# Untuned task order, PE filler matmuls accumulated into the live output bank, rsqrt refinement on the Vector engine, and whole-tile column loads

A Trainium2 kernel in Tile, reviewed for correctness before it was run.

## The reference

~~~python
import numpy as np
import jax
import jax.numpy as jnp
def _softmax(x, axis=-1):
    return jax.nn.softmax(x, axis=axis)
def _gelu(x):
    return jax.nn.gelu(x, approximate=True)
def _silu(x):
    return jax.nn.silu(x)
def _sigmoid(x):
    return jax.nn.sigmoid(x)
def _layernorm(x, axis=-1, eps=1e-5):
    m = jnp.mean(x, axis=axis, keepdims=True)
    v = jnp.var(x, axis=axis, keepdims=True)
    return (x - m) / jnp.sqrt(v + eps)
def _scatter_add(tgt, idx, src, axis=0):
    return tgt.at[idx].add(src)
def _segment_sum(src, seg, n):
    return jax.ops.segment_sum(src, seg, n)
kernel_name = 'mk_adj_preln_d1_adj_64_b566e2'
def setup_inputs(seed: int = 0):
    np.random.seed(seed)
    _w = jnp.asarray
    def _rec_inputs():
        import jax
        import jax.numpy as jnp
        _gk = jax.random.key(seed)
        x = -9.806e-05 + 1 * jax.random.normal(jax.random.fold_in(_gk, 1), (4096, 64), jnp.float32)
        _w = (1.0 + jnp.arange(4096, dtype=jnp.float32)) ** -0.5
        _w = _w / _w.mean()
        _pij = jnp.clip(0.00390625 * _w[:, None] * _w[None, :], 0.0, 1.0)
        _a = jax.random.uniform(jax.random.fold_in(_gk, 2), (4096, 4096)) < _pij
        _af = _a.astype(jnp.float32)
        adj = _af
        return x, adj
    x, adj = _rec_inputs()
    def _L0_gnn_setup():
        import jax, jax.numpy as jnp
        import numpy as np
        N, D_IN, D_OUT = (8192, 64, 64)
        MAX_NEIGH = 100
        DECAY = 0.5
        key = jax.random.key(seed)
        k1, k2, k3, k4 = jax.random.split(key, 4)
        stdv = 1.0 / np.sqrt(D_OUT)
        inputs = {'input': jax.random.normal(k1, (N, D_IN), dtype=jnp.float32), 'adj': jax.random.randint(k2, (N, N), 0, 2).astype(jnp.float32), 'weight': jax.random.uniform(k3, (D_IN, D_OUT), minval=-stdv, maxval=stdv, dtype=jnp.float32), 'bias': jax.random.uniform(k4, (D_OUT,), minval=-stdv, maxval=stdv, dtype=jnp.float32)}
        return inputs
    _L0_gnn_all = _L0_gnn_setup()
    _L0_gnn_in = {k: v for k, v in _L0_gnn_all.items() if k in ('weight', 'bias', )}
    del _L0_gnn_all
    return {
        "x": x,
        "adj": adj,
        "L0_gnn_weight": _L0_gnn_in["weight"],
        "L0_gnn_bias": _L0_gnn_in["bias"],
    }
def reference(x, adj, L0_gnn_weight, L0_gnn_bias):
    import jax
    import jax.numpy as jnp
    def _L0_gnn_ref(input, adj, weight, bias):
        import jax, jax.numpy as jnp
        import numpy as np
        N, D_IN, D_OUT = (8192, 64, 64)
        MAX_NEIGH = 100
        DECAY = 0.5
        support = input @ weight
        mask = (adj != 0).astype(support.dtype)
        rank = jnp.cumsum(mask, axis=1)
        deg = rank[:, -1:]
        k = jnp.minimum(deg, float(MAX_NEIGH))
        pos = rank - (deg - k)
        w = mask * jnp.where(pos > 0, DECAY ** (k - pos), 0.0)
        out = w @ support + bias
        return out
    h = jnp.maximum(_layernorm(x, axis=-1), 0.0)
    x = x + _L0_gnn_ref(h, adj, L0_gnn_weight, L0_gnn_bias)
    return x
~~~

## The kernel before

This version passed the check below.

~~~python
from contextlib import ExitStack
import concourse.bass as bass
import concourse.tile as tile
from concourse import mybir
from concourse.masks import make_identity
from concourse._compat import with_exitstack
F32 = mybir.dt.float32
F32R = mybir.dt.float32r
BF16 = mybir.dt.bfloat16
F16 = mybir.dt.float16
I8 = mybir.dt.int8
I32 = mybir.dt.int32
U32 = mybir.dt.uint32
U8 = mybir.dt.uint8
AF = mybir.ActivationFunctionType
ALU = mybir.AluOpType
AX = mybir.AxisListType
PE_E, DVE_E, ACT_E, POOL_E = (nc_engine for nc_engine in (
    mybir.EngineType.PE, mybir.EngineType.DVE, mybir.EngineType.Activation, mybir.EngineType.Pool))
MAX_NEIGH = 100
EPS = 1e-5
OFF = 104
SUB = 32
UNIT = 2.0 ** -9
LN2 = 0.6931471805599453
UNITS = [("rows", ((t, 0, 4), (t + 1, 0, 4))) for t in range(0, 30, 2)] + [("columns", ((30, 0, 4), (31, 0, 2), (31, 2, 4)))]
SPANS = {"rows": 8, "columns": 2}
STEP = {0: 2}
U = len(UNITS)
PIECES = [(u, i) for u, (_, pieces) in enumerate(UNITS) for i in range(len(pieces))]
LOADS = []
for u, i in PIECES:
    t, g0, g1 = UNITS[u][1][i]
    step = STEP.get(t, g1 - g0)
    LOADS += [(u, i, k, k + step) for k in range(g0, g1, step)]
DRAINS = [(g, 0, 4, True) for g in range(7)] + [(7, 0, 2, True), (7, 2, 3, True), (7, 3, 4, False)]
STORES = [(0, 0, 16), (1, 0, 12), (1, 12, 14), (1, 14, 15), (1, 15, 16)]
NA, NM, NT, NW, NV, NB = 4, 4, 4, 2, 5, 2
DUE = {
    "fetch": [-686, -126],
    "load": [724, 583, 273, 792, 448, 655, 939, 650, 1013, 730, -119, 964, 1305, 584, 218, 814, 1129, 955, 149, 993, 40,
    765, 956, 78, 684, 958, 306, 922, 424, 450, 164, 71, 1115, 730],
    "load_rest": [-204],
    "turn": [359, 315, 260, 710, 487, 222, 133, -266],
    "turned": [-185, -335, 64, -727, -1045, -251, -968, -881],
    "center": [360, -58, 207, -35],
    "square": [-87, -1268, -175, 619],
    "relu": [-239, 514, 1391, -334],
    "spread": [-680, -580, -580, 15],
    "support": [21, 24, 95, 42],
    "scale": [861, -308, -468, -124],
    "root": [844],
    "power": [174],
    "constants": [-220, -1059],
    "order_of": [1056],
    "count": [1111],
    "counted": [10],
    "first": [-514, -397, -30, -113],
    "second": [-417, 143, 783, 704],
    "convert": [482, 1025, 204, 226, 727, 309, 981, 1114, 367, 687, 1132, 1067, 867, 1749, 1371, 1701, 256, 1583, 1540,
    856, 1257, 1456, 1412, 1612, 1915, 1541, 2485, 1819, 1871, 2184, 1807, 1638, 1616, 2086],
    "flip": [-114, 308, 291, 923, 674, -114, 690, 807, -100, 831, 543, 437, 630, 1887, 1255, 1800, 979, 1228, 961, 744,
    1153, 1971, 1323, 1552, 1990, 1126, 1724, 1289, 2088, 1984, 2223, 1296, 1905, 2123],
    "totals": [-3, 552, -46, 841, 433, 189, 81, 601, 415, -464, -591, 136, 611, 1280, 503, 1008, 578, 335, 987, 424,
    685, 602, 1305, -158, 1197, 1439, 1190, 839, 1469, 919, 1061, 1251, 1091],
    "split": [761, 727, 1045, 717, 751, 769, -156, 772, 17, 1132, 865, 862, 499, 667, 955, 987, 1510, 1187, 1234, 350,
    1194, 1337, 750, 878, 1289, 1830, 1061, 1369, 1498, 1532, 1176, 1109, 1727],
    "suffix": [183, 405, -150, 111, 631, -317, 930, 770, 128, 167, 1286, 587, 1533, 512, 1005, 852, 704, 676, 956, 1751,
    1680, 1362, 1491, 577, 1388, 1268, 1495, 1814, 1765, 1130, 1431, 1709, 2042],
    "clamp": [321, 347, 443, 415, 222, 598, 567, 424, 121, 506, 857, 749, 466, 653, 638, 701, 1299, 997, 674, -57, 972,
    1295, 1419, 477, 1910, 863, 1576, 1079, 584, 801, 1235, 1277, 1913],
    "place": [-25, 778, 16, 550, 117, -32, 40, -6, 92, 41, -143, 48, 468, -231, -158, 1140, 356, 68, 498, 801, 768,
    1322, 971, 1992, 893, 1057, 834, 1829, 1233, 1823, 1881, 1472, 1293],
    "weigh": [-539, -10, 974, 122, -11, -72, 83, 150, 27, 775, 317, 129, -832, -333, -51, 636, 535, 294, 532, 123, 180,
    378, 466, -70, 639, 222, 730, 838, 795, 370, 3, 64, 752, 536, 729, 774, 139, 88, 559, 654, 785, 582, 88, 787, 1053,
    118, 807, 706, 489, 825, 591, 69, 761, 655, 427, 704, 340, 743, -9, 457, 789, 281, 1115, 479, 792, 1172, 665, 313,
    1129, 1711, 790, 1140, 1070, 953, 1054, 509, 1453, 384, 1493, 842, 315, 782, 467, 940, 983, 1433, 1265, 954, 1411,
    876, 1666, 1502, 1255, 848, 803, 1220, 1400, 1237, 1021, 1867, 1311, 858, 1342, 1376, 1740, 1425, 1760, 1471, 2210,
    1505, 1441, 1561, 1791, 1838, 1656, 2274, 2036, 1458, 1383, 852, 799, 1464, 848, 1978, 1179, 1428, 1547, 1352, 796,
    2201, 1653, 1588],
    "aggregate": [405, 292, 97, 611, -155, 1241, -31, 842, 332, 334, 1114, 914, 1063, 882, 706, 826, 632, 748, 1116,
    423, 423, 679, 89, 819, 525, 722, 392, 807, 611, 1238, 1392, -269, 1280, 824, 135, 740, 1044, 980, 682, 959, 368,
    650, 826, 977, 447, 432, 945, 564, 860, 911, 943, 1550, 795, 1481, 1191, 503, 690, 693, 824, 516, 1094, 676, 1580,
    2035, 1092, 1330, 876, 1281, 1390, 1259, 1542, 2317, 1637, 1016, 1566, 1168, 1392, 1083, 962, 1526, 1048, 1123,
    1190, 1017, 661, 1207, 2606, 1891, 1494, 1205, 1663, 1458, 782, 2062, 1503, 2022, 1500, 2071, 2003, 1841, 1219,
    1977, 1613, 827, 1835, 2025, 1748, 1355, 1745, 1953, 2096, 2431, 899, 2009, 1570, 1701, 1819, 1985, 2681, 1641,
    1109, 2260, 2265, 2409, 2272, 1848, 924, 1875],
    "drain": [64, 247, 512, 1185, 1142, 1625, 1534, 1794, 1955, 2201],
    "turn_back": [1333, 1555, 2261, 2462, 2286, 2762, 2419, 1952, 2550, 2777],
    "finish": [403, 912, 821, 1212, 1760, 2467, 1688, 2395, 2803, 2383],
    "store": [10242, 11508, 11343, 11289, 10767],
}
WAIT = 250, 60, 150, 60, 0
PE, DVE, ACT, POOL, SP = range(5)
def width(u, i):
    _, g0, g1 = UNITS[u][1][i]
    return 64 * (g1 - g0)
def offset(u, i):
    return sum(width(u, k) // 2 for k in range(i))
def tasks():
    found = {}
    def task(f, args, engine, due, hold, lag, needs, pool=None):
        if f in DUE:
            due = DUE[f][sum(k[0] == f for k in found)] / 10
        found[f, *args] = f, args, engine, due, hold, lag, needs, pool
    at, when = 6.0, {}
    for u, i in PIECES:
        at += width(u, i) * 5 / 256
        when[u, i] = at
    for r in range(2):
        task("fetch", (r,), SP, 0.5, 0, 0, [])
    def tile_of(n):
        u, i = LOADS[n][:2]
        return UNITS[u][1][i][0]
    for n in range(len(LOADS)):
        task("load", (n,), SP, n, 0, 0, [("convert", m) for m in range(n) if tile_of(m) == tile_of(n) - NA])
    task("load_rest", (), SP, 4, 0, 0, [("load", 2)])
    for h in range(2):
        for t0 in range(0, 16, 4):
            task("turn", (h, t0), PE, 0, 430, 680, [("fetch", h)], ("v", ("turned", h, t0)))
            task("turned", (h, t0), ACT, 0, 480, 640, [("turn", h, t0)])
    for n in range(4):
        task("center", (n,), PE, 1, 860, 1060, [("turned", 1, 12)], ("v", ("relu", n)))
        task("square", (n,), ACT, 1, 480, 640, [("center", n)])
        task("relu", (n,), ACT, 2, 480, 640, [("square", n)])
    for n in range(4):
        task("spread", (n,), PE, 2, 850, 1050, [("square", n)])
    for n in range(4):
        task("support", (n,), PE, 15, 890, 1090, [("relu", n), ("power",)], ("v", ("scale", n)))
        task("scale", (n,), DVE, 10, 610, 730, [("support", n), ("power",)])
    task("root", (), DVE, 3, 480, 600, [("spread", 3)])
    task("power", (), POOL, 3, 2600, 2700, [("root",)])
    task("constants", (0,), DVE, 0, 600, 650, [])
    task("constants", (1,), DVE, 6, 1700, 1750, [])
    task("order_of", (), DVE, 1, 1200, 1250, [("constants", 0)])
    task("count", (), PE, 14, 180, 360, [("order_of",)], ("v", ("counted",)))
    task("counted", (), DVE, 14, 160, 250, [("count",)])
    for i in (0, 2, 1, 3):
        task("first", (i,), ACT, 15, 520, 650, [("scale", i % 2 * 2 + 1), ("support", 3)])
        task("second", (i,), DVE, 15, 610, 740, [("first", i)])
    for n, (u, i, k0, k1) in enumerate(LOADS):
        k = k1 - k0
        due = when[u, i]
        hold = 622 * k + 20
        task("convert", (n,), DVE, due, hold, hold + 170, [("load", n)], ("b", ("flip", n)))
        hold = 268 * k + (60 if UNITS[u][0] == "rows" else 120)
        o = PIECES.index((u, i))
        task("flip", (n,), DVE, due + 2, hold, hold + 120, [("convert", n)] + ([("place", *PIECES[o - NT])] if o >= NT else []))
    for u, i in PIECES:
        kind, pieces = UNITS[u]
        due, w = when[u, i] + 3, width(u, i)
        task("totals", (u, i), PE, due, 470 * w // 512 + 95, 470 * w // 512 + 315, [("flip", n) for n, part in enumerate(LOADS) if part[:2] == (u, i)], ("t", ("split", u, i)))
        task("split", (u, i), ACT, due + 0.5, 2 * w * 833 // 1000 + 50, 2 * w * 833 // 1000 + 190, [("totals", u, i)])
        hold = (650 if kind == "rows" else 350) * w // 256
        task("suffix", (u, i), PE, due + 1, hold, hold + 220, [("split", u, i)], ("t", ("clamp", u, i)))
        task("clamp", (u, i), DVE, due + 1.5, w * 1042 // 1000 + 125, w * 1042 // 1000 + 245, [("suffix", u, i), ("counted",)])
        hold = 750 if w == 256 else 650
        task("place", (u, i), PE, due + 2, hold, hold + 220, [("clamp", u, i), ("constants", 1)], ("v", *[("weigh", u, i, j) for j in range(4)]))
        for j in range(4):
            hold = 4 * w * 833 // 1000 + 52
            needs = [("place", u, i)] + ([("second", j) for j in range(4)] if u == 1 else [])
            task("weigh", (u, i, j), ACT, due + 3 + j, hold, hold + 140, needs, ("w", ("aggregate", u, 7)) if i == j == 0 else None)
    for u, (kind, pieces) in enumerate(UNITS):
        last = len(pieces) - 1
        for k in range(8):
            needs = [("weigh", u, last, 3), ("second", k % 4)] if kind == "rows" else [("weigh", u, last, k // 2), ("second", k // 2)]
            t = pieces[0][0]
            if k == 0 and t % 4 == 0 and t:
                needs += [("drain", d) for d in range(len(DRAINS)) if DRAINS[d][0] == t // 4 - 1]
            task("aggregate", (u, k), PE, when[u, last] + 8 + k, 480, 720, needs)
    for d, (g, i0, i1, on_act) in enumerate(DRAINS):
        u = max(u for u in range(U) if any(g * 4 + i0 <= t < g * 4 + i1 for t, _, _ in UNITS[u][1]))
        due = when[u, len(UNITS[u][1]) - 1] + 15
        k = i1 - i0
        task("drain", (d,), ACT if on_act else DVE, due, 107 * k + 130 if on_act else 134 * k + 125, 107 * k + 270 if on_act else 134 * k + 250, [("aggregate", u, 7)])
        task("turn_back", (d,), PE, due + 1, 109 * k, 109 * k + 230, [("drain", d)], ("t", ("finish", d)))
        task("finish", (d,), DVE, due + 1.5, 2 * (67 * k + 130), 2 * (67 * k + 130) + 60, [("turn_back", d)])
    for s, (r, t0, t1) in enumerate(STORES):
        ends = [d for d, (g, i0, i1, _) in enumerate(DRAINS) if r * 16 + t0 < g * 4 + i1 and g * 4 + i0 < r * 16 + t1]
        task("store", (s,), SP, 1000 + s, 0, 2000, [("finish", d) for d in ends] + [("load", len(LOADS) - 1)])
    return found
SIZES = {"v": NV, "t": NB, "b": NM, "w": NW}
FREE = 1200, 3400, 4000, 5500, 800
FULL = {"place"}
def dma_ns(f, args):
    if f == "fetch":
        return 1250
    u, _, k0, k1 = LOADS[args[0]]
    return (k1 - k0) * (1288 if UNITS[u][0] == "columns" else 1224 if k1 - k0 == 4 else 1247)
def plan():
    todo, kinds = tasks(), {}
    for key, (f, args, engine, *_) in todo.items():
        kinds.setdefault((engine, f), []).append(key)
    ready, free = {None: 0}, list(FREE)
    landed, taken, order = 0, {p: [] for p in SIZES}, []
    while kinds:
        heads = []
        for kind, keys in kinds.items():
            f, args, engine, due, hold, lag, needs, pool = todo[keys[0]]
            if pool:
                needs = needs + (taken[pool[0]] + list(pool[1:]))[:-SIZES[pool[0]]][-len(pool) + 1:]
            if all(r in ready for r in needs):
                heads.append((max([free[engine]] + [ready[r] for r in needs]), due, engine, kind))
        soon, _, engine, _ = min(heads)
        _, at, kind = min((due, at, kind) for at, due, e, kind in heads if e == engine and at <= soon + WAIT[engine])
        key = kinds[kind].pop(0)
        if not kinds[kind]:
            del kinds[kind]
        f, args, _, _, hold, lag, _, pool = todo[key]
        if pool:
            taken[pool[0]] += pool[1:]
        if f in ("load", "fetch"):
            lag = max(landed - at, 2450) + dma_ns(f, args)
            landed = at + lag
        if f in FULL:
            hold, lag = hold + 95, lag + 95
        ready[key] = at + lag + 60
        free[engine] = at + hold
        order.append((at, len(order), hold, engine == PE, f, args))
    return [o[:1] + o[2:] for o in sorted(order, key=lambda o: o[:2])]
@with_exitstack
def kernel_body(
    ctx: ExitStack,
    tc: tile.TileContext,
    x: bass.AP,
    adj: bass.AP,
    weight: bass.AP,
    bias: bass.AP,
    out: bass.AP,
):
    nc = tc.nc
    P = 128
    N, D = x.shape
    B = N // P
    E = 4
    H = 2
    HB = B // H
    RT = N // P
    HT = RT // H
    TG = 4
    W = TG * P
    const = ctx.enter_context(tc.tile_pool(name="const", bufs=1))
    setup = ctx.enter_context(tc.tile_pool(name="setup", bufs=1))
    apool = ctx.enter_context(tc.tile_pool(name="apool", bufs=NA))
    bpool = ctx.enter_context(tc.tile_pool(name="bpool", bufs=NM))
    mpool = ctx.enter_context(tc.tile_pool(name="mpool", bufs=NT))
    wpool = ctx.enter_context(tc.tile_pool(name="wpool", bufs=NW))
    dpool = ctx.enter_context(tc.tile_pool(name="dpool", bufs=1))
    bhpool = ctx.enter_context(tc.tile_pool(name="bhpool", bufs=2))
    opool = ctx.enter_context(tc.tile_pool(name="opool", bufs=1))
    ps_t = ctx.enter_context(tc.tile_pool(name="ps_t", bufs=NB, space=bass.MemoryType.PSUM))
    ps_v = ctx.enter_context(tc.tile_pool(name="ps_v", bufs=NV, space=bass.MemoryType.PSUM))
    ps_a = ctx.enter_context(tc.tile_pool(name="ps_a", bufs=1, space=bass.MemoryType.PSUM))
    adj_v = adj.rearrange("(r p t) n -> p r t n", r=H, t=HT)
    out_v = out.rearrange("(r p t) d -> p r t d", r=H, t=HT)
    xr_v = x.rearrange("(r p t) d -> p r t d", r=H, t=HT)
    quarters = adj.rearrange("(r g p t) (q n) -> r t q p g n", r=H, g=E, t=HT, q=E)
    early = wpool.tile([P, 16 * W], F32R, name="wk").bitcast(F32)
    xt = early[:, 2 * B * D:3 * B * D]
    xs = early[:, :B * D].rearrange("p (b d) -> p b d", d=D)
    rx = early[:, B * D:2 * B * D].rearrange("p (b i) -> p b i", i=P)
    tiles = {}
    xr = const.tile([P, H, HT, D], F32, name="xr")
    def load(n):
        u, i, k0, k1 = LOADS[n]
        kind, pieces = UNITS[u]
        t = pieces[i][0]
        if t not in tiles:
            tiles[t] = apool.tile([P, N], F32, tag="a_sb", name="a_sb")
        if kind == "rows":
            nc.sync.dma_start(tiles[t][:, k0 * N // 4:k1 * N // 4], adj_v[:, t // HT, t % HT, k0 * N // 4:k1 * N // 4])
        else:
            to = tiles[t].rearrange("(q p) (g n) -> q p g n", q=E, g=E)
            for q in range(E):
                nc.sync.dma_start(to[q, :, k0:k1, :], quarters[t // HT, t % HT, q, :, k0:k1, :])
    def fetch(r):
        nc.sync.dma_start(xr[:, r, :, :], xr_v[:, r, :, :])
    w2 = setup.tile([P, H, D], F32, name="w2")
    bias_sb = const.tile([P, 1], F32, name="bias_sb")
    def load_rest():
        nc.sync.dma_start(bias_sb[:D], bias.rearrange("(d o) -> d o", o=1))
    junk = setup.tile([P, 2 * P], BF16, name="junk")
    nc.vector.memset(junk, 0.0)
    nc.vector.memset(w2, 0.0)
    nc.vector.memset(bias_sb, 0.0)
    for h in range(H):
        nc.scalar.dma_start(w2[h * D:(h + 1) * D, h, :], weight)
    pi = setup.tile([P, 6], I32, name="pi")
    nc.gpsimd.iota(pi[:, 0:1], pattern=[[0, 1]], base=0, channel_multiplier=1)
    bits = setup.tile([P, 5], I32, name="bits")
    for i, b in enumerate((4, 96, 3, 31, 24)):
        nc.gpsimd.memset(bits[:, i:i + 1], b)
    thr = setup.tile([P, 4, SUB], F32, name="thr")
    quarter = setup.tile([P, 4, SUB], F32, name="quarter")
    near = const.tile([P, P], F16, name="near")
    rest, far = ({k: const.tile([P, P], F16, name=f"{n}_{k}") for k in ("rows", "columns")} for n in ("rest", "far"))
    past = const.tile([P, P], F16, name="past")
    excess = const.tile([P, 1], F32, name="excess")
    for to, step in ((thr, 1), (quarter, 0)):
        nc.gpsimd.memset(to, 4096.0)
        nc.gpsimd.iota(to[:, :, 4:20], pattern=[[32, 4], [step, 16]], base=0, channel_multiplier=0,
                       allow_small_or_imprecise_dtypes=True)
    idx = setup.tile([P, 2, 4, SUB], F32, name="idx")
    nc.gpsimd.iota(idx, pattern=[[8, 2], [1, 4], [0, SUB]], base=4, channel_multiplier=0, allow_small_or_imprecise_dtypes=True)
    base = 257 * OFF + 1088 * (OFF - SUB + 1)
    fours = setup.tile([P, 2, 4], F32, name="fours")
    nc.gpsimd.iota(fours[:, 0, :], pattern=[[1, 4]], base=20, channel_multiplier=0, allow_small_or_imprecise_dtypes=True)
    for i, c in enumerate((1088 * UNIT, 2.0 ** 23 * UNIT, base * UNIT // 1, base * UNIT % 1)):
        nc.gpsimd.memset(fours[:, 1, i:i + 1], c)
    lane = setup.tile([P, 4, SUB], F32, name="lane")
    nc.gpsimd.iota(lane, pattern=[[0, 4], [1, SUB]], base=0, channel_multiplier=0, allow_small_or_imprecise_dtypes=True)
    ident = const.tile([P, P], F32, name="ident")
    make_identity(nc, ident)
    less = setup.tile([P, H, D], F32, name="less")
    nc.vector.memset(less, 0.0)
    ones = setup.tile([P, H], F32, name="ones")
    nc.vector.memset(ones, 0.0)
    for h in range(H):
        nc.vector.memset(ones[h * D:(h + 1) * D, h:h + 1], 1.0)
    for h in range(H):
        q = slice(h * D, (h + 1) * D)
        nc.vector.tensor_scalar(less[q, h, :], ident[q, q], -1.0 / D, None, op0=ALU.add)
    tri = const.tile([P, P], F16, name="tri")
    nc.gpsimd.memset(tri, 1.0)
    nc.gpsimd.affine_select(out=tri, in_=tri, compare_op=ALU.is_gt, fill=0.0, base=0,
                            pattern=[[-1, P]], channel_multiplier=1)
    nc.gpsimd.affine_select(out=tri.rearrange("p (b l) -> p b l", l=SUB), in_=tri.rearrange("p (b l) -> p b l", l=SUB),
                            compare_op=ALU.is_ge, fill=0.0, base=SUB - 1, pattern=[[SUB, 4], [0, SUB]], channel_multiplier=-1)
    nc.gpsimd.affine_select(out=tri, in_=tri, compare_op=ALU.not_equal, fill=-float(OFF), base=0,
                            pattern=[[-1, P]], channel_multiplier=1)
    band = const.tile([P, 2 * SUB - 4], F16, name="band")
    nc.gpsimd.memset(band, 0.0)
    for q in range(4):
        nc.gpsimd.memset(band[q * SUB:(q + 1) * SUB, SUB - 4 + q:SUB - 3 + q], 257.0)
    over = setup.tile([P, 1], F16, name="over")
    nc.gpsimd.memset(over, -136.0)
    pf = setup.tile([P, 6], F32, name="pf")
    row = pf[:, 4:5]
    where = const.tile([P, 2, P], F16, name="where")
    one = setup.tile([P, 1], F32, name="one")
    used = setup.tile([P, 1], F32, name="used")
    def order_of():
        sub = setup.tile([P, 4], F32, name="sub")
        nc.vector.tensor_scalar(sub[:, 2:3], pf[:, 3:4], 32.0, 1.0, op0=ALU.mult, op1=ALU.add)
        nc.vector.tensor_scalar(sub[:, 3:4], sub[:, 2:3], 1.0, None, op0=ALU.add)
        nc.vector.scalar_tensor_tensor(sub[:, 0:1], pf[:, 1:2], 2.0, sub[:, 2:3], op0=ALU.mult, op1=ALU.add)
        nc.vector.scalar_tensor_tensor(sub[:, 0:1], pf[:, 2:3], 2.0 ** -5, sub[:, 0:1], op0=ALU.mult, op1=ALU.add)
        nc.vector.tensor_scalar(sub[:, 1:2], sub[:, 0:1], 4.0, None, op0=ALU.add)
        nc.vector.tensor_scalar(sub, sub, used, -1.0, op0=ALU.mult, op1=ALU.add)
        at, at4 = (t.rearrange("p j r -> p (j r)") for t in (thr, quarter))
        nc.vector.tensor_scalar(past, at4, sub[:, 2:3], None, op0=ALU.is_lt)
        nc.vector.tensor_scalar(rest["columns"], at, sub[:, 1:2], None, op0=ALU.is_lt)
        nc.vector.tensor_scalar(far["columns"], at4, sub[:, 3:4], None, op0=ALU.is_lt)
        nc.vector.scalar_tensor_tensor(near, at, sub[:, 0:1], rest["columns"], op0=ALU.is_lt, op1=ALU.subtract)
        for to in (rest, far):
            nc.vector.tensor_sub(to["rows"], to["columns"], past)
    def constants(n):
        if n == 0:
            nc.vector.tensor_tensor(pi[:, 1:], pi[:, 0:1].to_broadcast([P, 5]), bits, op=ALU.bitwise_and)
            nc.vector.tensor_copy(pf, pi)
            nc.vector.tensor_scalar(used, pf[:, 5:6], 8.0, None, op0=ALU.is_equal)
            nc.vector.tensor_scalar(one, row, 20.0, -1.0, op0=ALU.is_ge, op1=ALU.mult)
        elif n == 1:
            col = setup.tile([P, 5], F32, name="col")
            nc.vector.scalar_tensor_tensor(col[:, :4], fours[:, 0, :], row, fours[:, 1, :], op0=ALU.is_equal, op1=ALU.mult)
            nc.vector.reduce_sum(col[:, 4:5], col[:, 1:4], axis=AX.X)
            fixed = setup.tile([P, 4, SUB], F32, name="fixed")
            nc.vector.tensor_scalar(fixed, lane, col[:, 0:1], col[:, 4:5], op0=ALU.mult, op1=ALU.add)
            row4 = setup.tile([P, 1], F32, name="row4")
            nc.vector.tensor_scalar(row4, row, -4.0, None, op0=ALU.add)
            pick = setup.tile([P, 2, P], F32, name="pick")
            idx_v = idx.rearrange("p a j l -> p a (j l)")
            nc.vector.tensor_scalar(pick, idx_v, row, 2.0 ** -8, op0=ALU.is_equal, op1=ALU.mult)
            nc.vector.scalar_tensor_tensor(pick, idx_v, row4, pick, op0=ALU.is_equal, op1=ALU.add)
            nc.vector.scalar_tensor_tensor(where, pick, 256 * UNIT,
                                           fixed.rearrange("p j l -> p (j l)").unsqueeze(1).to_broadcast([P, 2, P]),
                                           op0=ALU.mult, op1=ALU.add)
    hr = const.tile([P, B, 2, D], F32R, name="hr")
    sq = xs.rearrange("p (b s) d -> p b (s d)", s=2)
    none = ps_a.tile([P, W], F32, tag="acc", name="none")
    def warm(n):
        for i in range(n):
            nc.tensor.matmul(none[:, :2 * P], junk[:, :P], junk, start=True, stop=True)
    pxs, ns = {}, {}
    def turn(h, t0):
        pv = pxs[h, t0] = ps_v.tile([P, P, 4], F32, tag="v", name="px")
        for t in range(4):
            nc.tensor.transpose(pv[:D, :, t], xr[:, h, t0 + t, :], ident)
    def turned(h, t0):
        to = xt.rearrange("d (p t) -> d p t", t=HT)[h * D:(h + 1) * D, :, t0:t0 + 4]
        nc.scalar.activation(to, pxs.pop((h, t0))[:D], AF.Copy)
    def center(n):
        pxs[n] = ps_v.tile([P, W], F32, tag="v", name="pc")
        nc.tensor.matmul(pxs[n], less.rearrange("p h d -> p (h d)"), xt[:, n * W:(n + 1) * W], start=True, stop=True)
    def square(n):
        nc.scalar.activation(sq[:, 4 * n:4 * n + 4, :], pxs[n].rearrange("p (b l) -> p b l", b=4), AF.Square, scale=D ** -0.5)
    def relu(n):
        nc.scalar.activation(rx[:, 4 * n:4 * n + 4, :], pxs.pop(n).rearrange("p (b l) -> p b l", b=4), AF.Relu)
    def spread(n):
        if n == 0:
            pxs["var"] = ps_a.tile([P, W], F32, tag="acc", name="pd")
        for b in range(4 * n, 4 * n + 4):
            nc.tensor.matmul(pxs["var"][:, H * b:H * (b + 1)], sq[:, b, :], ones, start=True, stop=True)
    def root():
        var, ns["y"], ns["t"] = (setup.tile([P, HB, H], F32, name=n) for n in ("var", "y", "t"))
        nc.vector.tensor_scalar(var, pxs.pop("var")[:, :HB * H].rearrange("p (b h) -> p b h", h=H), EPS, 2.0 ** -76, op0=ALU.add, op1=ALU.mult)
        nc.vector.tensor_scalar(ns["y"].bitcast(I32), var.bitcast(I32), 1, None, op0=ALU.logical_shift_right)
        nc.vector.tensor_scalar(ns["y"].bitcast(I32), ns["y"].bitcast(I32), -1.0, 1597463007.0, op0=ALU.mult, op1=ALU.add)
        ns["v"] = var
    def power():
        y, t, v = ns["y"], ns["t"], ns["v"]
        nc.gpsimd.tensor_scalar(v, v, -0.5, None, op0=ALU.mult)
        for i in range(3):
            nc.gpsimd.tensor_tensor(t, y, y, op=ALU.mult)
            nc.gpsimd.tensor_tensor(t, t, v, op=ALU.mult)
            nc.gpsimd.tensor_scalar(t, t, 1.5, None, op0=ALU.add)
            nc.gpsimd.tensor_tensor(y, y, t, op=ALU.mult)
    def support(n):
        pp = pxs["s", n] = ps_v.tile([P, 4, H, D], F32, tag="v", name="pp")
        for b in range(4):
            nc.tensor.matmul(pp[:, b, :, :], rx[:, 4 * n + b, :], w2.rearrange("p h d -> p (h d)"), start=True, stop=True)
    def scale(n):
        nc.vector.tensor_mul(xs.rearrange("p (h b) d -> p b h d", h=H)[:, 4 * n:4 * n + 4, :, :], pxs.pop(("s", n)),
                             ns["y"][:, 4 * n:4 * n + 4, :].unsqueeze(3).to_broadcast([P, 4, H, D]))
    def piece(i):
        return slice(i * HB // 2, (i + 1) * HB // 2)
    def first(i):
        nc.scalar.activation(hr[:, piece(i), 0, :], xs[:, piece(i), :], AF.Copy)
    def second(i):
        nc.vector.tensor_sub(hr[:, piece(i), 1, :], xs[:, piece(i), :], hr[:, piece(i), 0, :].bitcast(F32))
    def count():
        pxs["count"] = ps_v.tile([P, W], F32, tag="v", name="pn")
        nc.tensor.matmul(pxs["count"][:, :1], near, over, start=True, stop=True)
    def counted():
        nc.vector.tensor_scalar(excess, pxs.pop("count")[:, :1], one, None, op0=ALU.add)
    masks, words, wts, accs, pts, sums8, behind, vs = {}, {}, {}, {}, {}, {}, {}, {}
    def convert(n):
        u, i, k0, k1 = LOADS[n]
        t, k = UNITS[u][1][i][0], 2 * (k1 - k0)
        words[n] = bpool.tile([P, HT // 2 * P, E], U8, name="m8")
        m_v = words[n][:, :k * P, :].rearrange("p (k q) e -> p k e q", q=P)
        a_v = tiles[t][:, k0 * N // 4:k1 * N // 4].rearrange("p (k e q) -> p k e q", e=E, q=P)
        nc.vector.tensor_scalar(m_v, a_v, 0.0, 64.0, op0=ALU.not_equal, op1=ALU.add)
    def flip(n):
        u, i, k0, k1 = LOADS[n]
        kind, pieces = UNITS[u]
        k = 2 * (k1 - k0)
        if (u, i) not in masks:
            masks[u, i] = mpool.tile([P, 4, W // 2, 2], F16, name="mt")
        to = masks[u, i].rearrange("p c i e -> p c (i e)").bitcast(F32)[:, :, :width(u, i)]
        m_v = words.pop(n).rearrange("p q e -> p (q e)").bitcast(F32)[:, :k * P].rearrange("p (k c l) -> p k c l", c=4, l=SUB)
        if kind == "rows":
            nc.vector.transpose(to.rearrange("p c (h r) -> p h c r", r=SUB)[:, 2 * k0:2 * k1], m_v)
        else:
            to = to.rearrange("p c (h g r) -> p h g c r", h=2, r=SUB)
            g0 = pieces[i][1]
            for h in range(2):
                nc.vector.transpose(to[:, h, k0 - g0:k1 - g0], m_v[:, h::2])
    def totals(u, i):
        w = width(u, i)
        tot = pts[u, i, "n"] = ps_t.tile([P, W], F32, tag="t", name="tot")
        for a in range(2):
            for c in range(4):
                nc.tensor.matmul(tot[SUB * c:SUB * (c + 1), :w], band[:, SUB - 12 - 4 * a:2 * SUB - 12 - 4 * a],
                                 masks[u, i][:, c, :w, a], start=(a == 0), stop=(a == 1), skip_group_check=True)
    def split(u, i):
        w = width(u, i)
        sums8[u, i] = dpool.tile([P, 2, W // 2], F16, name="sums8")
        nc.scalar.activation(sums8[u, i][:, :, :w], pts.pop((u, i, "n"))[:, :w].bitcast(U8).rearrange("p (i f) -> p f i", f=4)[:, :2, :],
                             AF.Copy, bias=-136.0)
    def suffix(u, i):
        kind, w = UNITS[u][0], width(u, i)
        px = pts[u, i, "s"] = ps_t.tile([P, W], F32, tag="t", name="ps")
        one8, all8 = (sums8[u, i][:, f, :w] for f in range(2))
        todo = [(px[:, :w], near, one8), (px[:, :w], rest[kind], all8)]
        n = w // SPANS[kind]
        todo += [(px[:, :w - d * n], far[kind], all8[:, d * n:]) for d in range(1, SPANS[kind])]
        if kind == "columns":
            todo += [(px[:, n:w], past, all8[:, :n])]
        for k, (o, l, m) in enumerate(todo):
            nc.tensor.matmul(o, l, m, start=(k == 0), stop=(k == len(todo) - 1), skip_group_check=True)
    def clamp(u, i):
        w = width(u, i)
        behind[u, i] = bhpool.tile([P, W // 2], F16, name="behind")
        nc.vector.tensor_scalar(behind[u, i][:, :w], pts.pop((u, i, "s"))[:, :w], excess, float(MAX_NEIGH), op0=ALU.subtract, op1=ALU.min)
    def place(u, i):
        w = width(u, i)
        for j in range(4):
            vs[u, i, j] = ps_v.tile([P, W], F32, tag="v", name="v")
        for a in range(2):
            for j in range(4):
                q = slice(SUB * j, SUB * (j + 1))
                nc.tensor.matmul(vs[u, i, j][:, a * w:(a + 1) * w], where[q, a, :], behind[u, i][q, :w],
                                 start=(a == 0), stop=False, skip_group_check=True)
        for c in range(4):
            for j in range(4):
                q = slice(SUB * j, SUB * (j + 1))
                nc.tensor.matmul(vs[u, i, j][SUB * c:SUB * (c + 1), :2 * w], tri[q, q],
                                 masks[u, i][q, c, :w, :].rearrange("p i a -> p a i"), start=False, stop=True, skip_group_check=True)
    def weigh(u, i, j):
        kind, pieces = UNITS[u]
        if u not in wts:
            wts[u] = wpool.tile([P, 16 * W], F32R, name="wk")
        w = width(u, i)
        v = vs.pop((u, i, j))[:, :2 * w].bitcast(U8).rearrange("p (x r f) -> p f x r", f=4, x=2 * SPANS[kind])[:, :2]
        if kind == "rows":
            to = wts[u].rearrange("p (s x i j r) -> p i j s x r", s=2, x=16, i=2, j=4)[:, i, j]
        else:
            at = offset(u, i)
            to = wts[u].rearrange("p (j s x n) -> p j s x n", j=4, s=2, x=4)[:, j, :, :, at:at + w // 2]
        nc.scalar.activation(to, v, AF.Exp, scale=-LN2, bias=-38.0 * LN2)
    def aggregate(u, k):
        kind, pieces = UNITS[u]
        t = pieces[0][0]
        g, at = t // TG, t % TG * P
        if g not in accs:
            accs[g] = ps_a.tile([P, W], F32, tag="acc", name="acc")
        if kind == "rows":
            wk = wts[u].rearrange("p (s a h n) -> p s a h n", s=2, a=2, h=8)
            a = k // 4
            todo = [(h * 4 + 2 * a + s, wk[:, s, a, h, :]) for h in (k % 4 * 2, k % 4 * 2 + 1) for s in range(2)]
        else:
            wk = wts[u].rearrange("p (j s a h n) -> p j s a h n", j=4, s=2, a=2, h=2)
            j, a = k // 2, k % 2
            todo = [(j * 8 + h * 4 + 2 * a + s, wk[:, j, s, a, h, :]) for h in range(2) for s in range(2)]
        for m, (b, w) in enumerate(todo):
            nc.tensor.matmul(accs[g][:, at:at + 2 * P], hr[:, b, :, :].rearrange("p s d -> p (s d)"), w, start=(k == m == 0),
                             stop=(k == 7 and m == 3), skip_group_check=True)
    sums = {}
    def drain(d):
        g, i0, i1, on_act = DRAINS[d]
        w = (i1 - i0) * P
        sums[d] = opool.tile([P, W], F32, name="acc_sb") if on_act else opool.tile([P, P], F32, name="acc_part")
        if on_act:
            nc.scalar.activation(sums[d][:, :w], accs[g][:, i0 * P:i1 * P], AF.Identity, bias=bias_sb)
        else:
            nc.vector.tensor_scalar(sums[d][:, :w], accs[g][:, i0 * P:i1 * P], bias_sb, None, op0=ALU.add)
    def turn_back(d):
        g, i0, i1, _ = DRAINS[d]
        pts["o", d] = ps_t.tile([P, TG, 2, D], F32, tag="t", name="po")
        for k in range(i1 - i0):
            nc.tensor.transpose(pts["o", d][:, k, :, :].rearrange("p s d -> p (s d)"), sums[d][:, k * P:(k + 1) * P], ident)
    def finish(d):
        g, i0, i1, _ = DRAINS[d]
        t = slice((g * TG + i0) % HT, (g * TG + i0) % HT + i1 - i0)
        o = xr[:, g * TG // HT, t, :]
        po = pts.pop(("o", d))
        nc.vector.tensor_add(o, po[:, :i1 - i0, 0, :], o)
        nc.vector.tensor_add(o, po[:, :i1 - i0, 1, :], o)
    def store(s):
        r, t0, t1 = STORES[s]
        nc.sync.dma_start(out_v[:, r, t0:t1, :], xr[:, r, t0:t1, :])
    does = {f.__name__: f for f in (
        load, fetch, load_rest, constants, order_of, count, counted, turn, turned, center, square, relu, spread, root, power,
        support, scale, first, second, convert, flip, totals, split, suffix, clamp, place, weigh, aggregate,
        drain, turn_back, finish, store)}
    end = 1200
    for at, hold, on_pe, f, args in plan():
        if on_pe:
            if end is not None and at - end > 700:
                warm(int(at - end) // 215)
            end = None if f == "spread" or end is None else at + hold
        does[f](*args)
    last = {}
    for i in nc.cur_bb.bb.instructions:
        if i.engine in (PE_E, DVE_E, ACT_E, POOL_E):
            if i.engine in last:
                tc.add_manual_dep(i, last[i.engine], mybir.DependencyInfo(
                    mybir.DependencyClass.NoSync, mybir.DependencyReason.DATA), reason="program order")
            last[i.engine] = i.name
_INS = ['x', 'adj', 'L0_gnn_weight', 'L0_gnn_bias']
_OUTS = [((4096, 64), 'float32')]
def kernel(**inputs):
    import numpy as _np
    import concourse.bacc as _bacc
    import concourse.tile as _tile
    from concourse import mybir as _mybir
    from concourse.bass_utils import run_bass_kernel_spmd as _run
    nc = _bacc.Bacc("TRN2", target_bir_lowering=False, num_devices=1)
    arrays, args = {}, []
    for name in _INS:
        a = _np.ascontiguousarray(inputs[name])
        arrays[f"in_{name}_dram"] = a
        args.append(nc.dram_tensor(f"in_{name}_dram", a.shape, _mybir.dt.from_np(a.dtype), kind="ExternalInput").ap())
    for i, (shape, dtype) in enumerate(_OUTS):
        dt = _mybir.dt.from_np(_np.dtype(dtype))
        args.append(nc.dram_tensor(f"out_{i}_dram", shape, dt, kind="ExternalOutput").ap())
    with _tile.TileContext(nc) as tc:
        kernel_body(tc, *args)
    r = _run(nc, [arrays], core_ids=[0])
    got = tuple(r.results[0][f"out_{i}_dram"] for i in range(len(_OUTS)))
    return got[0]
~~~

## The change

The change drops the tuned `DUE` table, so the planner orders tasks by its built-in due values. It lets `plan()` decide how many filler matmuls keep the PE array busy, from the rows streamed in the last 3400 ns. The filler goes into the bank already held for accumulation: a spare half before the first `aggregate`, then zeros added to the running sum. The rsqrt Newton steps move from GpSimd to three fused Vector ops per iteration, and each column-layout block is loaded by one 128-partition DMA instead of four 32-partition ones.

~~~diff
--- before.py
+++ after.py
@@ -35,62 +35,9 @@
     LOADS += [(u, i, k, k + step) for k in range(g0, g1, step)]
 DRAINS = [(g, 0, 4, True) for g in range(7)] + [(7, 0, 2, True), (7, 2, 3, True), (7, 3, 4, False)]
 STORES = [(0, 0, 16), (1, 0, 12), (1, 12, 14), (1, 14, 15), (1, 15, 16)]
 NA, NM, NT, NW, NV, NB = 4, 4, 4, 2, 5, 2
-DUE = {
-    "fetch": [-686, -126],
-    "load": [724, 583, 273, 792, 448, 655, 939, 650, 1013, 730, -119, 964, 1305, 584, 218, 814, 1129, 955, 149, 993, 40,
-    765, 956, 78, 684, 958, 306, 922, 424, 450, 164, 71, 1115, 730],
-    "load_rest": [-204],
-    "turn": [359, 315, 260, 710, 487, 222, 133, -266],
-    "turned": [-185, -335, 64, -727, -1045, -251, -968, -881],
-    "center": [360, -58, 207, -35],
-    "square": [-87, -1268, -175, 619],
-    "relu": [-239, 514, 1391, -334],
-    "spread": [-680, -580, -580, 15],
-    "support": [21, 24, 95, 42],
-    "scale": [861, -308, -468, -124],
-    "root": [844],
-    "power": [174],
-    "constants": [-220, -1059],
-    "order_of": [1056],
-    "count": [1111],
-    "counted": [10],
-    "first": [-514, -397, -30, -113],
-    "second": [-417, 143, 783, 704],
-    "convert": [482, 1025, 204, 226, 727, 309, 981, 1114, 367, 687, 1132, 1067, 867, 1749, 1371, 1701, 256, 1583, 1540,
-    856, 1257, 1456, 1412, 1612, 1915, 1541, 2485, 1819, 1871, 2184, 1807, 1638, 1616, 2086],
-    "flip": [-114, 308, 291, 923, 674, -114, 690, 807, -100, 831, 543, 437, 630, 1887, 1255, 1800, 979, 1228, 961, 744,
-    1153, 1971, 1323, 1552, 1990, 1126, 1724, 1289, 2088, 1984, 2223, 1296, 1905, 2123],
-    "totals": [-3, 552, -46, 841, 433, 189, 81, 601, 415, -464, -591, 136, 611, 1280, 503, 1008, 578, 335, 987, 424,
-    685, 602, 1305, -158, 1197, 1439, 1190, 839, 1469, 919, 1061, 1251, 1091],
-    "split": [761, 727, 1045, 717, 751, 769, -156, 772, 17, 1132, 865, 862, 499, 667, 955, 987, 1510, 1187, 1234, 350,
-    1194, 1337, 750, 878, 1289, 1830, 1061, 1369, 1498, 1532, 1176, 1109, 1727],
-    "suffix": [183, 405, -150, 111, 631, -317, 930, 770, 128, 167, 1286, 587, 1533, 512, 1005, 852, 704, 676, 956, 1751,
-    1680, 1362, 1491, 577, 1388, 1268, 1495, 1814, 1765, 1130, 1431, 1709, 2042],
-    "clamp": [321, 347, 443, 415, 222, 598, 567, 424, 121, 506, 857, 749, 466, 653, 638, 701, 1299, 997, 674, -57, 972,
-    1295, 1419, 477, 1910, 863, 1576, 1079, 584, 801, 1235, 1277, 1913],
-    "place": [-25, 778, 16, 550, 117, -32, 40, -6, 92, 41, -143, 48, 468, -231, -158, 1140, 356, 68, 498, 801, 768,
-    1322, 971, 1992, 893, 1057, 834, 1829, 1233, 1823, 1881, 1472, 1293],
-    "weigh": [-539, -10, 974, 122, -11, -72, 83, 150, 27, 775, 317, 129, -832, -333, -51, 636, 535, 294, 532, 123, 180,
-    378, 466, -70, 639, 222, 730, 838, 795, 370, 3, 64, 752, 536, 729, 774, 139, 88, 559, 654, 785, 582, 88, 787, 1053,
-    118, 807, 706, 489, 825, 591, 69, 761, 655, 427, 704, 340, 743, -9, 457, 789, 281, 1115, 479, 792, 1172, 665, 313,
-    1129, 1711, 790, 1140, 1070, 953, 1054, 509, 1453, 384, 1493, 842, 315, 782, 467, 940, 983, 1433, 1265, 954, 1411,
-    876, 1666, 1502, 1255, 848, 803, 1220, 1400, 1237, 1021, 1867, 1311, 858, 1342, 1376, 1740, 1425, 1760, 1471, 2210,
-    1505, 1441, 1561, 1791, 1838, 1656, 2274, 2036, 1458, 1383, 852, 799, 1464, 848, 1978, 1179, 1428, 1547, 1352, 796,
-    2201, 1653, 1588],
-    "aggregate": [405, 292, 97, 611, -155, 1241, -31, 842, 332, 334, 1114, 914, 1063, 882, 706, 826, 632, 748, 1116,
-    423, 423, 679, 89, 819, 525, 722, 392, 807, 611, 1238, 1392, -269, 1280, 824, 135, 740, 1044, 980, 682, 959, 368,
-    650, 826, 977, 447, 432, 945, 564, 860, 911, 943, 1550, 795, 1481, 1191, 503, 690, 693, 824, 516, 1094, 676, 1580,
-    2035, 1092, 1330, 876, 1281, 1390, 1259, 1542, 2317, 1637, 1016, 1566, 1168, 1392, 1083, 962, 1526, 1048, 1123,
-    1190, 1017, 661, 1207, 2606, 1891, 1494, 1205, 1663, 1458, 782, 2062, 1503, 2022, 1500, 2071, 2003, 1841, 1219,
-    1977, 1613, 827, 1835, 2025, 1748, 1355, 1745, 1953, 2096, 2431, 899, 2009, 1570, 1701, 1819, 1985, 2681, 1641,
-    1109, 2260, 2265, 2409, 2272, 1848, 924, 1875],
-    "drain": [64, 247, 512, 1185, 1142, 1625, 1534, 1794, 1955, 2201],
-    "turn_back": [1333, 1555, 2261, 2462, 2286, 2762, 2419, 1952, 2550, 2777],
-    "finish": [403, 912, 821, 1212, 1760, 2467, 1688, 2395, 2803, 2383],
-    "store": [10242, 11508, 11343, 11289, 10767],
-}
+DUE = {}
 WAIT = 250, 60, 150, 60, 0
 PE, DVE, ACT, POOL, SP = range(5)
 def width(u, i):
     _, g0, g1 = UNITS[u][1][i]
@@ -128,9 +75,9 @@
     for n in range(4):
         task("support", (n,), PE, 15, 890, 1090, [("relu", n), ("power",)], ("v", ("scale", n)))
         task("scale", (n,), DVE, 10, 610, 730, [("support", n), ("power",)])
     task("root", (), DVE, 3, 480, 600, [("spread", 3)])
-    task("power", (), POOL, 3, 2600, 2700, [("root",)])
+    task("power", (), DVE, 3, 950, 1000, [("root",)])
     task("constants", (0,), DVE, 0, 600, 650, [])
     task("constants", (1,), DVE, 6, 1700, 1750, [])
     task("order_of", (), DVE, 1, 1200, 1250, [("constants", 0)])
     task("count", (), PE, 14, 180, 360, [("order_of",)], ("v", ("counted",)))
@@ -186,8 +133,12 @@
     if f == "fetch":
         return 1250
     u, _, k0, k1 = LOADS[args[0]]
     return (k1 - k0) * (1288 if UNITS[u][0] == "columns" else 1224 if k1 - k0 == 4 else 1247)
+def rows_of(f, args):
+    w = width(*args[:2]) if f in ("totals", "suffix", "place") else 0
+    return {"turn": 512, "center": 2048, "support": 2048, "totals": 2 * w, "suffix": 5 * w, "place": 4 * w, "aggregate": 1024,
+            "turn_back": 256}.get(f, 0)
 def plan():
     todo, kinds = tasks(), {}
     for key, (f, args, engine, *_) in todo.items():
         kinds.setdefault((engine, f), []).append(key)
@@ -215,10 +166,19 @@
         if f in FULL:
             hold, lag = hold + 95, lag + 95
         ready[key] = at + lag + 60
         free[engine] = at + hold
-        order.append((at, len(order), hold, engine == PE, f, args))
-    return [o[:1] + o[2:] for o in sorted(order, key=lambda o: o[:2])]
+        order.append((at, len(order), hold, engine, f, args))
+    spent, end, result = [], 1200, []
+    for at, _, hold, engine, f, args in sorted(order):
+        idle = 0
+        if engine == PE:
+            recent = sum(rows for when, rows in spent if when > at - 3400)
+            idle = max(0, min(int((at - end) * 0.6) // 110, (3400 - recent) // 256))
+            spent += [(at, rows_of(f, args) + 256 * idle)]
+            end = at + hold
+        result.append((at, idle, f, args))
+    return result
 @with_exitstack
 def kernel_body(
     ctx: ExitStack,
     tc: tile.TileContext,
@@ -269,11 +229,10 @@
             tiles[t] = apool.tile([P, N], F32, tag="a_sb", name="a_sb")
         if kind == "rows":
             nc.sync.dma_start(tiles[t][:, k0 * N // 4:k1 * N // 4], adj_v[:, t // HT, t % HT, k0 * N // 4:k1 * N // 4])
         else:
-            to = tiles[t].rearrange("(q p) (g n) -> q p g n", q=E, g=E)
-            for q in range(E):
-                nc.sync.dma_start(to[q, :, k0:k1, :], quarters[t // HT, t % HT, q, :, k0:k1, :])
+            for k in range(k0, k1):
+                nc.sync.dma_start(tiles[t][:, k * N // 4:(k + 1) * N // 4], quarters[t // HT, t % HT, :, :, k, :])
     def fetch(r):
         nc.sync.dma_start(xr[:, r, :, :], xr_v[:, r, :, :])
     w2 = setup.tile([P, H, D], F32, name="w2")
     bias_sb = const.tile([P, 1], F32, name="bias_sb")
@@ -376,12 +335,13 @@
                                            fixed.rearrange("p j l -> p (j l)").unsqueeze(1).to_broadcast([P, 2, P]),
                                            op0=ALU.mult, op1=ALU.add)
     hr = const.tile([P, B, 2, D], F32R, name="hr")
     sq = xs.rearrange("p (b s) d -> p b (s d)", s=2)
-    none = ps_a.tile([P, W], F32, tag="acc", name="none")
+    idle = [ps_a.tile([P, W], F32, tag="acc", name="none")]
     def warm(n):
-        for i in range(n):
-            nc.tensor.matmul(none[:, :2 * P], junk[:, :P], junk, start=True, stop=True)
+        for i in range(n if idle else 0):
+            at = 0 if accs else 2 * P
+            nc.tensor.matmul(idle[0][:, at:at + 2 * P], junk[:, :P], junk, start=not accs, stop=not accs, skip_group_check=True)
     pxs, ns = {}, {}
     def turn(h, t0):
         pv = pxs[h, t0] = ps_v.tile([P, P, 4], F32, tag="v", name="px")
         for t in range(4):
@@ -397,9 +357,9 @@
     def relu(n):
         nc.scalar.activation(rx[:, 4 * n:4 * n + 4, :], pxs.pop(n).rearrange("p (b l) -> p b l", b=4), AF.Relu)
     def spread(n):
         if n == 0:
-            pxs["var"] = ps_a.tile([P, W], F32, tag="acc", name="pd")
+            pxs["var"] = idle[0]
         for b in range(4 * n, 4 * n + 4):
             nc.tensor.matmul(pxs["var"][:, H * b:H * (b + 1)], sq[:, b, :], ones, start=True, stop=True)
     def root():
         var, ns["y"], ns["t"] = (setup.tile([P, HB, H], F32, name=n) for n in ("var", "y", "t"))
@@ -408,14 +368,12 @@
         nc.vector.tensor_scalar(ns["y"].bitcast(I32), ns["y"].bitcast(I32), -1.0, 1597463007.0, op0=ALU.mult, op1=ALU.add)
         ns["v"] = var
     def power():
         y, t, v = ns["y"], ns["t"], ns["v"]
-        nc.gpsimd.tensor_scalar(v, v, -0.5, None, op0=ALU.mult)
         for i in range(3):
-            nc.gpsimd.tensor_tensor(t, y, y, op=ALU.mult)
-            nc.gpsimd.tensor_tensor(t, t, v, op=ALU.mult)
-            nc.gpsimd.tensor_scalar(t, t, 1.5, None, op0=ALU.add)
-            nc.gpsimd.tensor_tensor(y, y, t, op=ALU.mult)
+            nc.vector.tensor_tensor(t, y, y, op=ALU.mult)
+            nc.vector.scalar_tensor_tensor(t, v, -0.5, t, op0=ALU.mult, op1=ALU.mult)
+            nc.vector.scalar_tensor_tensor(y, t, 1.5, y, op0=ALU.add, op1=ALU.mult)
     def support(n):
         pp = pxs["s", n] = ps_v.tile([P, 4, H, D], F32, tag="v", name="pp")
         for b in range(4):
             nc.tensor.matmul(pp[:, b, :, :], rx[:, 4 * n + b, :], w2.rearrange("p h d -> p (h d)"), start=True, stop=True)
@@ -525,12 +483,14 @@
             todo = [(j * 8 + h * 4 + 2 * a + s, wk[:, j, s, a, h, :]) for h in range(2) for s in range(2)]
         for m, (b, w) in enumerate(todo):
             nc.tensor.matmul(accs[g][:, at:at + 2 * P], hr[:, b, :, :].rearrange("p s d -> p (s d)"), w, start=(k == m == 0),
                              stop=(k == 7 and m == 3), skip_group_check=True)
+        idle[:] = [accs[g]]
     sums = {}
     def drain(d):
         g, i0, i1, on_act = DRAINS[d]
         w = (i1 - i0) * P
+        idle.clear()
         sums[d] = opool.tile([P, W], F32, name="acc_sb") if on_act else opool.tile([P, P], F32, name="acc_part")
         if on_act:
             nc.scalar.activation(sums[d][:, :w], accs[g][:, i0 * P:i1 * P], AF.Identity, bias=bias_sb)
         else:
@@ -553,14 +513,10 @@
     does = {f.__name__: f for f in (
         load, fetch, load_rest, constants, order_of, count, counted, turn, turned, center, square, relu, spread, root, power,
         support, scale, first, second, convert, flip, totals, split, suffix, clamp, place, weigh, aggregate,
         drain, turn_back, finish, store)}
-    end = 1200
-    for at, hold, on_pe, f, args in plan():
-        if on_pe:
-            if end is not None and at - end > 700:
-                warm(int(at - end) // 215)
-            end = None if f == "spread" or end is None else at + hold
+    for at, spare, f, args in plan():
+        warm(spare)
         does[f](*args)
     last = {}
     for i in nc.cur_bb.bb.instructions:
         if i.engine in (PE_E, DVE_E, ACT_E, POOL_E):
~~~

## The check

The check is the build for the chip, then a run in the instruction-level simulator with its race detector on. The run must end, and the outputs must be finite and agree with the reference within bounds. The ways it can end:

A. it passes
B. a data race: two accesses to the same memory (SBUF, PSUM or DRAM) that nothing orders, a PSUM bank conflict among them
C. a semaphore race: a wait that different increments can meet, or an increment or clear that is not ordered with a wait and can change what the wait sees
D. deadlock or hang: instructions wait on each other for ever, whether the build finds the cycle, the simulator stops, or the run times out
E. NaN or inf turns up in an output or on the way
F. wrong values: finite, but they differ from the reference by more than the check allows
G. a read of memory that was never written or still holds another tile's data, or an access out of bounds
H. the build refuses the kernel: no space, an operand or instruction that the hardware rules do not allow, or a check of the builder such as low-precision accumulation
I. the chip stops the program with an error

## The review, before the run

**Filler into the accumulator (least trusted).** After the first `aggregate`, `warm` issues `idle[0][:, 0:256]` with `start=not accs`, that is start=False, and a zero product. This is harmless only where the written bits of columns 0..255 are set.

The first unit of each group (`t % 4 == 0`) sets them. The second unit writes columns 256..511, but its first matmul has `start=(k == m == 0)`. The Trainium skill's PSUM page says such a matmul clears the bits of the whole 2 KiB bank and leaves the data. A filler after that point and before `drain` would overwrite two finished row tiles with zeros. `place` already relies on the bank-wide clear, so the simulator must model it.

So the question is whether a filler can fall between `aggregate(odd u, 0)` and that group's `drain`, where `idle.clear()` stops it. A filler needs a PE gap of at least 184 ns and at most 3144 rows started in the last 3400 ns.

- All eight row aggregates need only `("weigh", u, last, 3)` (and the early `second`s). They become ready together and run at 480 ns and 1024 rows each.
- Due values are w+8..w+15, where w is `when` of the unit's last piece. Typically only `suffix` of the next unit's second piece (w+14) gets in between, and it is ready by then.
- Tracing the default plan for u=1: aggregates start at 48986, `suffix` cuts in at 52346, and the last aggregate starts at 52996. `drain` is ready at 53776 and ACT is free then. The only PE start in between is a `suffix` at 53554, a 78 ns gap with far more than 3144 rows recent.
- u=3 and u=5 repeat this: last aggregates at 73647 and 93608, drains at 74427 and 94388.
- The next piece that could hold ACT (`weigh`, due w+16) loses to `drain` (w+15). In the u=1 trace `drain` would have to slip at least about 2 µs past ready before the row count fell low enough.
- For the last group, `drain` 7 needs only `aggregate(14, 7)`. Its due of 171 beats `weigh(15, 2, *)`, so columns 0..255 are read before unit 15 clears the bits.

The hazard is latent, but the planned order appears to avoid it. Fillers do occur after even units, where the bits are set and zero is added.

**Filler before the first aggregate.** It uses columns 256..511 of `none`, while `spread` uses 0..31. Clearing bits keeps data, and each `spread` matmul is a complete group. `root` reads before `aggregate(0,0)` takes the one `acc` slot. After that `idle` points at the live tile or is empty, so no released tile is touched.

**Slots under the new order.** `v`, `t`, `b` and `w` slots are modelled in `plan()`. The unmodelled `sums8` (one buffer) was checked. Each traced `split` comes after the previous `suffix`, for example 52878 after 52346 and 63370 after 62834, so no ACT/PE cycle forms. `behind` has two buffers and each `clamp` follows `place` two pieces back. `acc_sb` for `drain` 8 waits on `turn_back` 7, which is emitted well before `aggregate(15, 7)`.

**Column load.** Destination partition q·32+p, column k·1024+n receives `quarters[.., q, p, k, n]`, the same mapping as before. The shapes differ: [128, 1024] against [4, 32, 1024], equal in element count. A builder that demands equal shapes would refuse this. The SBUF side still steps partitions only in dim 0. The skill's DMA page derives the engine count from each side's own slowest dim, so differing dims are normal there.

**Newton on Vector.** `t = (v·-0.5)·t` and `y = (t+1.5)·y` are the same algebra as before. They run in place elementwise, and `t` is written before it is read.

**Synchronisation.** Tile generates all semaphores, the same-engine chain follows emission order, and bank tracking orders filler against `root` and `drain`. `junk` is zeroed, so no NaN enters.

Chances: A 0.67, B 0.02, C 0.01, D 0.04, E 0.01, F 0.12, G 0.02, H 0.10, I 0.01.

Forecast: A

## The result

The version passed the check.

## An earlier try

An earlier version of this change deadlocked:

~~~text
DeadlockException: Deadlock detected!
Tile pd_296 (needed by I-297, InstMatmult from kernel.py::362) is waiting for a slot of tag 'acc' of pool 'ps_a' (bufs=1); all of that tag's slots are held by none_165.
Tile a_sb_400 (needed by I-401, InstDMACopy from kernel.py::231) is waiting for a slot of tag 'a_sb' (without tag= or offset=, a tile's tag is its name) of pool 'apool' (bufs=4); all of that tag's slots are held by a_sb_173, a_sb_175, a_sb_282, a_sb_319.
If the tiles on a line above must be live at the same time, raise bufs= for their tag or give some of them another tag.
  line 541, in kernel: with _tile.TileContext(nc) as tc:
~~~

From that version to this one:

~~~diff
--- before.py
+++ after.py
@@ -230,8 +230,8 @@
         if kind == "rows":
             nc.sync.dma_start(tiles[t][:, k0 * N // 4:k1 * N // 4], adj_v[:, t // HT, t % HT, k0 * N // 4:k1 * N // 4])
         else:
-            nc.sync.dma_start(tiles[t].rearrange("(q p) (g n) -> q p g n", q=E, g=E)[:, :, k0:k1, :],
-                              quarters[t // HT, t % HT, :, :, k0:k1, :])
+            for k in range(k0, k1):
+                nc.sync.dma_start(tiles[t][:, k * N // 4:(k + 1) * N // 4], quarters[t // HT, t % HT, :, :, k, :])
     def fetch(r):
         nc.sync.dma_start(xr[:, r, :, :], xr_v[:, r, :, :])
     w2 = setup.tile([P, H, D], F32, name="w2")
@@ -336,10 +336,11 @@
                                            op0=ALU.mult, op1=ALU.add)
     hr = const.tile([P, B, 2, D], F32R, name="hr")
     sq = xs.rearrange("p (b s) d -> p b (s d)", s=2)
-    none = ps_a.tile([P, W], F32, tag="acc", name="none")
+    idle = [ps_a.tile([P, W], F32, tag="acc", name="none")]
     def warm(n):
-        for i in range(n):
-            nc.tensor.matmul(none[:, :2 * P], junk[:, :P], junk, start=True, stop=True)
+        for i in range(n if idle else 0):
+            at = 0 if accs else 2 * P
+            nc.tensor.matmul(idle[0][:, at:at + 2 * P], junk[:, :P], junk, start=not accs, stop=not accs, skip_group_check=True)
     pxs, ns = {}, {}
     def turn(h, t0):
         pv = pxs[h, t0] = ps_v.tile([P, P, 4], F32, tag="v", name="px")
@@ -357,7 +358,7 @@
         nc.scalar.activation(rx[:, 4 * n:4 * n + 4, :], pxs.pop(n).rearrange("p (b l) -> p b l", b=4), AF.Relu)
     def spread(n):
         if n == 0:
-            pxs["var"] = ps_a.tile([P, W], F32, tag="acc", name="pd")
+            pxs["var"] = idle[0]
         for b in range(4 * n, 4 * n + 4):
             nc.tensor.matmul(pxs["var"][:, H * b:H * (b + 1)], sq[:, b, :], ones, start=True, stop=True)
     def root():
@@ -483,10 +484,12 @@
         for m, (b, w) in enumerate(todo):
             nc.tensor.matmul(accs[g][:, at:at + 2 * P], hr[:, b, :, :].rearrange("p s d -> p (s d)"), w, start=(k == m == 0),
                              stop=(k == 7 and m == 3), skip_group_check=True)
+        idle[:] = [accs[g]]
     sums = {}
     def drain(d):
         g, i0, i1, on_act = DRAINS[d]
         w = (i1 - i0) * P
+        idle.clear()
         sums[d] = opool.tile([P, W], F32, name="acc_sb") if on_act else opool.tile([P, P], F32, name="acc_part")
         if on_act:
             nc.scalar.activation(sums[d][:, :w], accs[g][:, i0 * P:i1 * P], AF.Identity, bias=bias_sb)
@@ -511,8 +514,8 @@
         load, fetch, load_rest, constants, order_of, count, counted, turn, turned, center, square, relu, spread, root, power,
         support, scale, first, second, convert, flip, totals, split, suffix, clamp, place, weigh, aggregate,
         drain, turn_back, finish, store)}
-    for at, idle, f, args in plan():
-        warm(idle)
+    for at, spare, f, args in plan():
+        warm(spare)
         does[f](*args)
     last = {}
     for i in nc.cur_bb.bb.instructions:
~~~

## Which parts matter

Each of these was run through the same check:

- the change without its part at lines 39 to 92 (from `DUE = {`) of the kernel before: deadlocked ("DeadlockException: Deadlock detected! / Tile sums8_719 (needed by I-720, InstActivation from kernel.py::480) is waiting for a slot of tag 'sums8' (without tag= or offset=, a tile's tag is its name) of pool 'dpool' (bufs=1); all of that tag's slots are held by sums8_662. / Tile ps_731 (needed by I-732, InstMatmult from kernel.py::492) is waiting for a slot of tag 't' of pool 'ps_t' (bufs=2); all of that tag's slots are held by tot_678, tot_721.")
- the change without its part at lines 219 to 275 (from `order.append((at, len(order), hold, engine == PE, f, args))`) of the kernel before: was refused by the build ("ValueError: too many values to unpack (expected 4) /   line 537, in kernel: kernel_body(tc, *args) /   line 509, in kernel_body: for at, spare, f, args in plan():")

## Why

**One tile for the filler and the variance.** The earlier try decides this point. In code order, `none` comes first, with the filler matmuls that write it. `pd` is made in `spread(0)`. Filler issued after `spread(0)` would still write `none`. `ps_a` has one buffer, so `pd_296` waited for the slot of `none_165`. Only filler writes `none`, so its release must have been waiting for filler placed behind `spread(0)` on the PE, which the "program order" chain keeps behind it. That last step is read from the code.

The kernel before avoided this by setting `end` to None at `spread`. This version instead makes `pxs["var"] = idle[0]`, so `spread` asks for no second slot. Filler takes columns 256..511 while `accs` is empty; `spread` writes columns 0..31 with single closed matmuls. `aggregate` sets `idle[:] = [accs[g]]`, so the old tile gets no later filler.

The `a_sb` line of that report is probably a consequence: loads wait for `convert`, and the Vector chain stands behind `root`. No run separates it.

**The single `sums8` buffer.** The run with the `DUE` table kept decides this one. By their numbers the tiles stand in the order `sums8_662`, `tot_678`, `sums8_719`, `tot_721`, `ps_731`. Each kind of task runs first in, first out, which gives the roles.
- The split that writes `sums8_719` needs the slot of `sums8_662`, which only that piece's `suffix` releases.
- That `suffix` writes `ps_731` and needs a slot of tag `t`, both held by `tot_678` and `tot_721`.
- `tot_678` is released by the waiting split, which closes the cycle.

`plan()` models the `t` slots, but `split` has no pool entry, so nothing in the planner protects `sums8`. By the code, what keeps the passing version clear is the built-in due order. For a row piece `suffix` is due at `when + 4`; the next row piece's `when` is five units later, so its `totals` is due at `when + 8`. Where both can start within `WAIT` of the PE's earliest task, the PE therefore takes the pending `suffix` first.

With the table kept, the only planner input for task order that differs from the kernel before is the `power` task: engine, hold and lag. `rows_of` affects filler only. By reading, that one move tipped the tuned order into the cycle; the move alone was not run.

**Zeros added to the live sum.** `junk` is zeroed, so filler with `start=not accs` adds nothing where the written bits of columns 0..255 are set. An even unit's first matmul sets them. An odd unit's first matmul has `start=(k == m == 0)` and clears the whole bank's bits, so filler between it and the `drain` that reads columns 0..255 would replace finished sums by zeros. The pass fits a plan with no such filler, but the filler positions were not printed, and no line forbids it.

**Column loads.** The SBUF side is now `tiles[t][:, k * N // 4:(k + 1) * N // 4]`, with all 128 partitions in dim 0. The earlier try split the partitions over `q p`; the Trainium skill's page "DMA: Bandwidth & Descriptors" says a later dim stepping whole partitions is mis-addressed. That form was not run past its deadlock.

**Newton steps.** `(v·-0.5)·t` and `(t+1.5)·y` are the same algebra, ordered by Tile on one engine. They were not run apart from the rest.

The run without the part at lines 219 to 275 of the kernel before takes out the new end of `plan()` and the new column loads together. It shows only that the caller unpacks four fields; it says nothing about these hazards.

## On a chip

No run above times the kernel or runs it on a chip, so whether the filler and the new order gain speed is open; nothing shown settles it. By the code, the filler keeps the sums intact only while it stays out of the odd-unit window, and whether it does follows from the planner's estimated times, which fix the emitted order in the same way for a simulator and a chip.

## The review in hindsight

The forecast was right. Two of its steps bear on the deadlocks shown above: the tile hand-over ("After that `idle` points at the live tile or is empty, so no released tile is touched") and the check of the unmodelled buffer ("Each traced `split` comes after the previous `suffix`"). The runs show that these two places were where neighbouring versions deadlocked.

There is a weakness in the weighting. The `sums8` check covers only the traced pieces and takes two sentences, while the bank-bit hazard takes the longest section of the review. D got 0.04 against 0.12 for F. The code shows why D deserved more care: `split` names no pool in `tasks()`, `dpool` has `bufs=1`, and `totals` and `suffix` share two `t` slots. A `split` placed before the previous piece's `suffix`, with another `totals` also ahead of that `suffix`, closes a cycle. The due order (`suffix` at `when + 4`, the next `totals` at `when + 8` for rows) would have been a further argument beside the sampled times, though not a proof: `plan()` lets the due value decide only among tasks of an engine that can start within `WAIT` of its earliest one.

The bit-clear hazard was described correctly and rightly called latent; the pass does not refute it.

## What to carry to other kernels

When a planner fixes the order in which code is emitted, list every pool it does not model and check the emitted order against those buffer counts: an order tuned for one task table can deadlock with another. Before filler work writes a single-buffer tile, check that no later tile of the same tag is first written ahead of the filler's last use. Filler that adds zeros to live PSUM columns leaves them intact only where their written bits are set, so check that no start matmul elsewhere in that bank, on the same quadrants, has cleared those bits before the filler runs.
